# A change to a kernel

A Trainium2 kernel in Tile for eight cores. Each change is traced through the code before it is run; then its result is given, and at the end why.

## The inputs

From the reference program:

~~~python
kernel_name = 'mk_flamingo_gated_d1_seqx_r4_268c7f'
~~~

The reference program's inputs, by name, type and shape, before any split over the cores:

~~~text
x: bfloat16 [32, 128, 512]
ctx_2048: bfloat16 [32, 128, 512]
g_xattn: bfloat16 [1]
g_ffn: bfloat16 [1]
L0_xattn_q_w: bfloat16 [512, 512]
L0_xattn_q_b: bfloat16 [512]
L0_xattn_k_w: bfloat16 [512, 512]
L0_xattn_k_b: bfloat16 [512]
L0_xattn_v_w: bfloat16 [512, 512]
L0_xattn_v_b: bfloat16 [512]
L0_xattn_k_img_w: bfloat16 [512, 512]
L0_xattn_k_img_b: bfloat16 [512]
L0_xattn_v_img_w: bfloat16 [512, 512]
L0_xattn_v_img_b: bfloat16 [512]
L0_xattn_o_w: bfloat16 [512, 512]
L0_xattn_o_b: bfloat16 [512]
L0_xattn_norm_q_w: bfloat16 [512]
L0_xattn_norm_k_w: bfloat16 [512]
L0_xattn_norm_k_img_w: bfloat16 [512]
L0_ffn_gate_w: bfloat16 [512, 8]
L0_ffn_up_w: bfloat16 [512, 2048]
L0_ffn_down_w: bfloat16 [2048, 512]
L0_ffn_expert_weight: bfloat16 [512, 512]
L0_ffn_ln_gamma: bfloat16 [512]
L0_ffn_ln_beta: bfloat16 [512]
~~~

## The kernel

This version passes the check below.

~~~python
import concourse.bass as bass
import concourse.tile as tile
from concourse import mybir
from concourse.libnrt import (
    PhysicalAddress,
    get_dma_mask_from_physical,
    logical_to_physical_core_id,
)
from concourse.masks import make_identity
BF = mybir.dt.bfloat16
F32 = mybir.dt.float32
ACT = mybir.ActivationFunctionType
ALU = mybir.AluOpType
AX = mybir.AxisListType
ENG = mybir.EngineType
P = 128
D = 512
NB = 4
KC = 4
INTER = 2048
NI = INTER // P
def input_shard_spec():
    c8 = ("core_a", "core_b", "hbm")
    return {"x": (c8, None, None), "ctx_2048": (c8, None, None)}
def kernel(tc: tile.TileContext, ins: dict, outs: list) -> None:
    nc = tc.nc
    out = outs[0]
    pe, act, dve, pool, sp = nc.tensor, nc.scalar, nc.vector, nc.gpsimd, nc.sync
    with tc.tile_pool(name="const", bufs=1) as cst, tc.tile_pool(
        name="work", bufs=2
    ) as wk, tc.tile_pool(name="psum", bufs=1, space=bass.MemoryType.PSUM) as pp:
        def ps(name, tag):
            return pp.tile([P, 512], F32, tag=tag, name=name)
        def psb(name, tag):
            return pp.tile([P, 1024], BF, tag=tag, name=name)
        def ps2(name, tag):
            return pp.tile([P, 2, 512], F32, tag=tag, name=name)
        act.preload_act_table_set("natural_log_exp_and_others")
        ident = cst.tile([P, P], BF, name="ident")
        make_identity(nc, ident[:])
        ctx_s = wk.tile([P, NB, D], BF, name="ctx_s", tag="raw", bufs=4)
        x_s = cst.tile([P, NB, D], BF, name="x_s")
        wk_s = wk.tile([P, KC, D], BF, name="wk_s", tag="raw", bufs=4)
        wq_s = wk.tile([P, KC, D], BF, name="wq_s", tag="raw", bufs=4)
        wv_s = wk.tile([P, KC, D], BF, name="wv_s", tag="raw", bufs=4)
        wo_s = wk.tile([P, KC, D], BF, name="wo_s", tag="raw", bufs=4)
        we_s = cst.tile([P, KC, D], BF, name="we_s")
        up_s = cst.tile([P, KC, INTER], BF, name="up_s")
        dn_s = cst.tile([P, NI, D], BF, name="dn_s")
        gw_s = cst.tile([P, KC, 8], BF, name="gw_s")
        vec = cst.tile([20, P], BF, name="vec")
        bo_row = cst.tile([1, D], BF, name="bo_row")
        gam_b = cst.tile([P, D], BF, name="gam_b")
        bet_b = cst.tile([P, D], BF, name="bet_b")
        g_b = cst.tile([P, 2], BF, name="g_b")
        def wview(w):
            return w[:, :].rearrange("(k p) c -> p k c", p=P)
        def ldvec(q, i, n):
            q.dma_start(
                out=vec[4 * i : 4 * i + 4, :],
                in_=ins["L0_xattn_" + n][:].rearrange("(k p) -> k p", p=P),
            )
        xv = ins["x"][:, :, :].rearrange("b p c -> p b c")
        cxv = ins["ctx_2048"][:, :, :].rearrange("b p c -> p b c")
        wkv = wview(ins["L0_xattn_k_img_w"])
        sp.dma_start(out=ctx_s[:, 0:2], in_=cxv[:, 0:2])
        act.dma_start(out=wk_s[:, 0:2], in_=wkv[:, 0:2])
        sp.dma_start(out=ctx_s[:, 2:4], in_=cxv[:, 2:4])
        act.dma_start(out=wk_s[:, 2:4], in_=wkv[:, 2:4])
        ldvec(sp, 0, "q_b")
        ldvec(act, 1, "k_img_b")
        ldvec(sp, 2, "norm_q_w")
        ldvec(act, 3, "norm_k_img_w")
        ldvec(sp, 4, "v_img_b")
        sp.dma_start(out=x_s[:, 0:2], in_=xv[:, 0:2])
        sp.dma_start(out=x_s[:, 2:4], in_=xv[:, 2:4])
        sp.dma_start(out=wq_s[:], in_=wview(ins["L0_xattn_q_w"]))
        sp.dma_start(out=g_b[:, 0:1], in_=ins["g_xattn"][:].partition_broadcast(P))
        sp.dma_start(out=g_b[:, 1:2], in_=ins["g_ffn"][:].partition_broadcast(P))
        sp.dma_start(out=wv_s[:], in_=wview(ins["L0_xattn_v_img_w"]))
        sp.dma_start(out=bo_row[:], in_=ins["L0_xattn_o_b"][:].unsqueeze(0))
        sp.dma_start(out=wo_s[:], in_=wview(ins["L0_xattn_o_w"]))
        sp.dma_start(out=gam_b[:], in_=ins["L0_ffn_ln_gamma"][:].partition_broadcast(P))
        sp.dma_start(out=bet_b[:], in_=ins["L0_ffn_ln_beta"][:].partition_broadcast(P))
        upv = ins["L0_ffn_up_w"][:, :].rearrange("(k p) i -> p k i", p=P)
        for h in range(2):
            sp.dma_start(out=up_s[:, 2 * h : 2 * h + 2], in_=upv[:, 2 * h : 2 * h + 2])
        sp.dma_start(out=gw_s[:], in_=wview(ins["L0_ffn_gate_w"]))
        sp.dma_start(out=we_s[:], in_=wview(ins["L0_ffn_expert_weight"]))
        dnv = wview(ins["L0_ffn_down_w"])
        for h in range(2):
            sp.dma_start(out=dn_s[:, 8 * h : 8 * h + 8], in_=dnv[:, 8 * h : 8 * h + 8])
        onesms = cst.tile([P, P], BF, name="onesms")
        dve.memset(onesms[:], 1.0 / D)
        ones32 = cst.tile([P, 32], BF, name="ones32")
        dve.memset(ones32[:], 1.0)
        ones_row = cst.tile([1, P], BF, name="ones_row")
        dve.memset(ones_row[:], 1.0)
        eps5 = cst.tile([P, 1], F32, name="eps5")
        dve.memset(eps5[:], 1e-5)
        eps6 = cst.tile([P, 1], F32, name="eps6")
        dve.memset(eps6[:], 1e-6)
        selc = cst.tile([P, 4], F32, name="selc")
        dve.tensor_reduce(
            out=selc[:], in_=ident[:].rearrange("p (j t) -> p t j", t=32)[:, 0:4, :], axis=AX.X, op=ALU.add
        )
        sel = cst.tile([P, 4, P], BF, name="sel")
        for g in range(4):
            dve.tensor_copy(out=sel[:, g, :], in_=selc[:, g : g + 1].to_broadcast([P, P]))
        mneg = [cst.tile([P, 4, 32], BF, name=f"mneg{b}") for b in range(NB)]
        for b in range(NB):
            dve.memset(mneg[b][:], 0.0)
        tg = cst.tile([P, 2], F32, name="tg")
        tge = cst.tile([P, 2], F32, name="tge")
        cv = cst.tile([P, 20], F32, name="cv")
        bq, bk, nq, nk, bv = (cv[:, 4 * i : 4 * i + 4] for i in range(5))
        wprod = cst.tile([P, 4], F32, name="wprod")
        wbk = cst.tile([P, 4], F32, name="wbk")
        bvrep = cst.tile([P, KC, P], BF, name="bvrep")
        def evac(eng, o, i):
            if eng is act:
                act.copy(out=o, in_=i)
            else:
                eng.tensor_copy(out=o, in_=i)
        def TR(dst, src, k2, tag, eng):
            t = psb("tp", tag)
            for kk in range(2):
                for r in range(4):
                    k = 2 * k2 + kk
                    pe.transpose(
                        out=t[:, kk * 512 + r * P : kk * 512 + (r + 1) * P],
                        in_=src[:, r, k * P : (k + 1) * P],
                        identity=ident[:],
                    )
            evac(eng, dst[:, 2 * k2 : 2 * k2 + 2, :], t[:].rearrange("p (a b) -> p a b", a=2))
        def stats(src, mv):
            st = wk.tile([P, 6], F32, name="bnst", tag="bnst", bufs=4)
            dve.bn_stats(out=st[:], in_=src)
            dve.bn_aggr(out=mv, in_=st[:])
        def rsqrt(o, i, eps, tag):
            t = wk.tile(list(i.shape), F32, name="lnt", tag=tag, bufs=1)
            act.activation(out=t[:], in_=i, func=ACT.Ln, bias=eps)
            act.activation(out=o, in_=t[:], func=ACT.Exp, scale=-0.5)
        def wkt(name):
            return wk.tile([P, KC, D], BF, name=name, tag="T", bufs=4)
        ctxT, wkT, xnT, wqT = wkt("ctxT"), wkt("wkT"), wkt("xnT"), wkt("wqT")
        kT = cst.tile([P, 4, D], BF, name="kT")
        qT = cst.tile([P, 4, D], BF, name="qT")
        class Proj:
            def __init__(self, nm, wT, rhsT, bias, ev_scale, ev_bias, dstT, mstag):
                self.nm, self.wT, self.rhsT, self.bias = nm, wT, rhsT, bias
                self.ev_scale, self.ev_bias, self.dstT, self.mstag = ev_scale, ev_bias, dstT, mstag
                self.pre = wk.tile([P, 4, D], BF, name=nm + "pre", tag="qkpre", bufs=2)
                self.sq = {}
                self.bank = {}
            def mm(self, ob):
                if ob % 2 == 0:
                    self.bank[ob // 2] = ps2(self.nm + "p", ("s", "st")[ob // 2])
                pq = self.bank[ob // 2][:, ob % 2, :]
                for k in range(KC):
                    pe.matmul(
                        pq, self.wT[:, k, ob * P : (ob + 1) * P], self.rhsT[:, k, :],
                        start=(k == 0), stop=(k == KC - 1),
                    )
                sq = self.sq[ob] = wk.tile([P, D], BF, name=self.nm + "sq", tag="qksq", bufs=3)
                act.activation(out=sq[:], in_=pq, func=ACT.Square, bias=self.bias[:, ob : ob + 1])
                if self.ev_scale is None:
                    act.activation(
                        out=self.pre[:, ob, :], in_=pq, func=ACT.Identity, bias=self.ev_bias[:, ob : ob + 1]
                    )
                else:
                    act.activation(
                        out=self.pre[:, ob, :], in_=pq, func=ACT.Identity, bias=self.ev_bias[:, ob : ob + 1],
                        scale=self.ev_scale[:, ob : ob + 1],
                    )
            def ms(self, ob):
                if ob == 0:
                    self.pms = ps(self.nm + "ms", self.mstag)
                pe.matmul(self.pms[:], onesms[:], self.sq[ob][:], start=(ob == 0), stop=(ob == 3))
            def fin(self):
                self.r = wk.tile([P, D], BF, name=self.nm + "r", tag="qkr")
                rsqrt(self.r[:], self.pms[:], eps6[:], "lnqk")
            def mul(self, ob):
                dve.tensor_tensor(out=self.dstT[:, ob, :], in0=self.pre[:, ob, :], in1=self.r[:], op=ALU.mult)
        with tc.manual_schedule(engines={ENG.PE, ENG.DVE, ENG.Activation}):
            TR(ctxT, ctx_s, 0, "t", dve)
            TR(ctxT, ctx_s, 1, "po", act)
            TR(wkT, wk_s, 0, "ps", dve)
            TR(wkT, wk_s, 1, "m", act)
            pvec = psb("pvec", "t")
            pe.transpose(out=pvec[:, 0:20], in_=vec[:], identity=ident[0:20, 0:20])
            dve.tensor_copy(out=cv[:], in_=pvec[:, 0:20])
            dve.scalar_tensor_tensor(
                out=wprod[:], in0=nq, scalar=float(32 ** -0.5), in1=nk, op0=ALU.mult, op1=ALU.mult
            )
            dve.tensor_tensor(out=wbk[:], in0=wprod[:], in1=bk, op=ALU.mult)
            mv1 = cst.tile([P, NB, 2], F32, name="mv1")
            rs1 = cst.tile([P, NB], F32, name="rs1")
            xn = cst.tile([P, NB, D], BF, name="xn")
            K = Proj("k", wkT, ctxT, bk, wprod, wbk, kT, "po")
            Q = Proj("q", wqT, xnT, bq, None, bq, qT, "po")
            K.mm(0)
            for b in range(NB):
                stats(x_s[:, b, :], mv1[:, b, :])
            nm1 = cst.tile([P, NB], F32, name="nm1")
            dve.tensor_scalar(out=nm1[:], in0=mv1[:, :, 0], scalar1=-1.0, scalar2=None, op0=ALU.mult)
            K.mm(1)
            rsqrt(rs1[:], mv1[:, :, 1], eps5[:], "lns")
            for b in range(NB):
                pool.tensor_scalar(
                    out=xn[:, b, :], in0=x_s[:, b, :], scalar1=nm1[:, b : b + 1], scalar2=rs1[:, b : b + 1],
                    op0=ALU.add, op1=ALU.mult,
                )
            K.ms(0)
            K.mm(2)
            K.ms(1)
            TR(wqT, wq_s, 0, "ps", dve)
            K.mm(3)
            K.ms(2)
            TR(wqT, wq_s, 1, "m", dve)
            TR(xnT, xn, 0, "t", dve)
            K.ms(3)
            TR(xnT, xn, 1, "ps", dve)
            Q.mm(0)
            K.fin()
            for ob in range(4):
                K.mul(ob)
            Q.mm(1)
            Q.ms(0)
            Q.mm(2)
            Q.ms(1)
            wvT = wkt("wvT")
            TR(wvT, wv_s, 0, "t", dve)
            Q.mm(3)
            Q.ms(2)
            TR(wvT, wv_s, 1, "m", dve)
            Q.ms(3)
            V = cst.tile([P, NB, D], BF, name="V")
            def VP(b, tag, eng):
                pv = ps("pv", tag)
                for k in range(KC):
                    pe.matmul(
                        pv[:], ctxT[:, k, b * P : (b + 1) * P], wvT[:, k, :], start=(k == 0), stop=(k == KC - 1)
                    )
                evac(eng, V[:, b, :], pv[:])
            Q.fin()
            for ob in range(4):
                Q.mul(ob)
            VP(0, "ps", act)
            VP(1, "t", act)
            act.activation(out=tge[:], in_=g_b[:], func=ACT.Exp, scale=2.0)
            dve.tensor_scalar(out=tge[:], in0=tge[:], scalar1=1.0, scalar2=None, op0=ALU.add)
            dve.reciprocal(out=tge[:], in_=tge[:])
            dve.tensor_scalar(out=tg[:], in0=tge[:], scalar1=-2.0, scalar2=1.0, op0=ALU.mult, op1=ALU.add)
            for k in range(KC):
                pool.tensor_copy(out=bvrep[:, k, :], in_=bv[:, k : k + 1].to_broadcast([P, P]))
            woT = wkt("woT")
            brep = cst.tile([P, D], F32, name="brep")
            gam2 = cst.tile([P, D], BF, name="gam2")
            bet2 = cst.tile([P, D], BF, name="bet2")
            x1b = cst.tile([P, NB, D], F32, name="x1b")
            xn2T = cst.tile([P, KC, D], BF, name="xn2T")
            st_ = {}
            def S(u):
                b, jp = divmod(u, 2)
                bs = slice(b * P, (b + 1) * P)
                s = st_["s", u] = ps2("s", "s")
                for g in range(4):
                    for jj in range(2):
                        j = 2 * jp + jj
                        rows = slice(32 * j, 32 * j + 32)
                        pe.matmul(
                            s[:, jj, g * P : (g + 1) * P], qT[rows, g, bs], kT[rows, g, bs],
                            start=True, stop=True, tile_position=(32 * j, 0),
                        )
            def MX(u):
                b, jp = divmod(u, 2)
                dve.tensor_reduce(
                    out=mneg[b][:, 2 * jp : 2 * jp + 2, 0:4],
                    in_=st_["s", u][:].rearrange("p a (g k) -> p a g k", g=4),
                    axis=AX.X, op=ALU.max, negate=True,
                )
            def M(u):
                b, jp = divmod(u, 2)
                rows = slice(64 * jp, 64 * jp + 64)
                pm = psb("pm", "t")
                pe.transpose(
                    out=pm[:, 0:P], in_=mneg[b][:].rearrange("p j t -> p (j t)"), identity=ident[:]
                )
                mT = st_["mT", u] = wk.tile([P, P], BF, name="mT", tag="mT")
                act.copy(out=mT[rows, :], in_=pm[rows, 0:P])
            def ST(u):
                b, jp = divmod(u, 2)
                bs = slice(b * P, (b + 1) * P)
                if jp == 0:
                    st_["PT", b] = wk.tile([P, 4, D], BF, name="PT", tag="qkpre", bufs=2)
                st = ps2("st", "st")
                mT = st_["mT", u]
                for g in range(4):
                    for jj in range(2):
                        j = 2 * jp + jj
                        rows = slice(32 * j, 32 * j + 32)
                        pe.matmul(
                            st[:, jj, g * P : (g + 1) * P], kT[rows, g, bs], qT[rows, g, bs],
                            start=True, stop=False, tile_position=(32 * j, 0),
                        )
                    for jj in range(2):
                        j = 2 * jp + jj
                        rows = slice(32 * j, 32 * j + 32)
                        pe.matmul(
                            st[:, jj, g * P : (g + 1) * P], sel[rows, g, :], mT[rows, :],
                            start=False, stop=True, tile_position=(32 * j, 0),
                        )
                act.activation(out=st_["PT", b][:, 2 * jp : 2 * jp + 2, :], in_=st[:], func=ACT.Exp)
            def PV(u):
                b, jp = divmod(u, 2)
                if jp == 0:
                    st_["psm", b] = ps("psm", "ps")
                    st_["po", b] = ps("po", "po")
                psm, po, PT = st_["psm", b], st_["po", b], st_["PT", b]
                for jj in range(2):
                    j = 2 * jp + jj
                    rows = slice(32 * j, 32 * j + 32)
                    pe.matmul(psm[rows, :], ones32[:], PT[:, j, :], start=True, stop=True, tile_position=(0, 32 * j))
                for g in range(4):
                    for jj in range(2):
                        j = 2 * jp + jj
                        h = 4 * g + j
                        rows = slice(32 * j, 32 * j + 32)
                        pe.matmul(
                            po[rows, g * P : (g + 1) * P], V[:, b, h * 32 : h * 32 + 32],
                            PT[:, j, g * P : (g + 1) * P], start=True, stop=True, tile_position=(0, 32 * j),
                        )
            def N1(b):
                rsum = st_["rsum", b] = wk.tile([P, D], F32, name="rsum", tag="rsum")
                act.activation(out=rsum[:], in_=st_["psm", b][:], func=ACT.Ln)
                act.activation(out=rsum[:], in_=rsum[:], func=ACT.Exp, scale=-1.0)
                xb = st_["xb", b] = wk.tile([P, D], F32, name="xb", tag="xb")
                pool.tensor_tensor(out=xb[:], in0=x_s[:, b, :], in1=brep[:], op=ALU.add)
            def N2(b):
                aT = st_["aT", b] = wk.tile([P, D], BF, name="aT", tag="aT")
                dve.tensor_tensor(out=aT[:], in0=st_["po", b][:], in1=st_["rsum", b][:], op=ALU.mult)
            def O(b):
                pout = st_["pout", b] = ps("pout", "m")
                aT = st_["aT", b]
                for g in range(4):
                    pe.matmul(pout[:], aT[:, g * P : (g + 1) * P], woT[:, g, :], start=(g == 0), stop=(g == 3))
            def X1(b):
                x1 = st_["x1", b] = wk.tile([P, D], F32, name="x1", tag="x1")
                dve.scalar_tensor_tensor(
                    out=x1[:], in0=st_["pout", b][:], scalar=tg[:, 0:1], in1=st_["xb", b][:],
                    op0=ALU.mult, op1=ALU.add,
                )
                mv = wk.tile([P, 2], F32, name="mv2", tag="mv2")
                nm = wk.tile([P, 1], F32, name="nm2", tag="nm2")
                rs = wk.tile([P, 1], F32, name="rs2", tag="rs2")
                stats(x1[:], mv[:])
                dve.tensor_scalar(out=nm[:], in0=mv[:, 0:1], scalar1=-1.0, scalar2=None, op0=ALU.mult)
                rsqrt(rs[:], mv[:, 1:2], eps5[:], "lnx")
                xn2 = st_["xn2", b] = wk.tile([P, D], BF, name="xn2", tag="xn2")
                pool.tensor_scalar(
                    out=xn2[:], in0=x1[:], scalar1=nm[:], scalar2=rs[:], op0=ALU.add, op1=ALU.mult
                )
                pool.tensor_tensor(out=x1b[:, b, :], in0=x1[:], in1=bet2[:], op=ALU.add)
            def X2(b, eng, tag="t"):
                xn2 = st_["xn2", b]
                t = psb("tp2", tag)
                for k in range(KC):
                    pe.transpose(out=t[:, k * P : (k + 1) * P], in_=xn2[:, k * P : (k + 1) * P], identity=ident[:])
                evac(eng, xn2T[:, :, b * P : (b + 1) * P], t[:, 0:512].rearrange("p (k q) -> p k q", k=KC))
            fin = cst.tile([P, NB, D], BF, name="fin")
            recv = cst.tile([P, NB, 7, D], BF, name="recv")
            hT = cst.tile([P, NI, D], BF, name="hT")
            sc = cst.tile([P, NB], F32, name="sc")
            def UP(half, i0, n, tag):
                hs = slice(half * 256, half * 256 + 256)
                ph = pp.tile([P, n, 256], F32, tag=tag, name="ph")
                for ii in range(n):
                    i = i0 + ii
                    for k in range(KC):
                        pe.matmul(
                            ph[:, ii, :], up_s[:, k, i * P : (i + 1) * P], xn2T[:, k, hs],
                            start=(k == 0), stop=(k == KC - 1),
                        )
                rl = wk.tile([P, n, 256], BF, name="rl", tag="rl", bufs=2)
                act.activation(out=rl[:], in_=ph[:], func=ACT.Relu)
                dve.tensor_tensor(out=hT[:, i0 : i0 + n, hs], in0=rl[:], in1=rl[:], op=ALU.mult)
            def GE(b, tg1, tg2):
                bs = slice(b * P, (b + 1) * P)
                pg = ps("pg", tg1)
                for k in range(KC):
                    pe.matmul(pg[:, 0:8], xn2T[:, k, bs], gw_s[:, k, :], start=(k == 0), stop=(k == KC - 1))
                m8 = wk.tile([P, 8], F32, name="m8", tag="m8")
                dve.max(out=m8[:], in_=pg[:, 0:8])
                dve.tensor_tensor(out=sc[:, b : b + 1], in0=m8[:, 0:1], in1=m8[:, 1:2], op=ALU.add)
                py = ps("py", tg2)
                for k in range(KC):
                    pe.matmul(py[:], xn2T[:, k, bs], we_s[:, k, :], start=(k == 0), stop=(k == KC - 1))
                ysb = st_["ysb", b] = wk.tile([P, D], F32, name="ysb", tag="ysb")
                act.activation(out=ysb[:], in_=py[:], func=ACT.Copy, scale=sc[:, b : b + 1])
            def DN(b, tag):
                bs = slice(b * P, (b + 1) * P)
                pd = st_["pd", b] = ps("pd", tag)
                for i in range(NI):
                    pe.matmul(pd[:], hT[:, i, bs], dn_s[:, i, :], start=(i == 0), stop=(i == NI - 1))
            def FIN(b):
                y = wk.tile([P, D], F32, name="y", tag="y")
                dve.tensor_tensor(out=y[:], in0=st_["pd", b][:], in1=st_["ysb", b][:], op=ALU.add)
                mv = wk.tile([P, 2], F32, name="mv3", tag="mv3")
                rs = wk.tile([P, 1], F32, name="rs3", tag="rs3")
                stats(y[:], mv[:])
                rsqrt(rs[:], mv[:, 1:2], eps5[:], "lny")
                dve.scalar_tensor_tensor(
                    out=y[:], in0=y[:], scalar=mv[:, 0:1], in1=gam2[:], op0=ALU.subtract, op1=ALU.mult
                )
                dve.scalar_tensor_tensor(
                    out=fin[:, b, :], in0=y[:], scalar=rs[:], in1=x1b[:, b, :], op0=ALU.mult, op1=ALU.add
                )
            S(0)
            MX(0)
            TR(woT, wo_s, 0, "m", act)
            M(0)
            S(1)
            MX(1)
            TR(woT, wo_s, 1, "po", act)
            ST(0)
            pbias = ps("pbias", "m")
            for k in range(KC):
                pe.matmul(pbias[:], bvrep[:, k, :], woT[:, k, :], start=(k == 0), stop=False)
            pe.matmul(pbias[:], ones_row[:], bo_row[:], start=False, stop=True)
            act.activation(out=brep[:], in_=pbias[:], func=ACT.Copy, scale=tg[:, 0:1])
            pool.tensor_scalar(
                out=gam2[:], in0=gam_b[:], scalar1=tg[:, 1:2], scalar2=1.0, op0=ALU.mult, op1=ALU.mult
            )
            pool.tensor_scalar(
                out=bet2[:], in0=bet_b[:], scalar1=tg[:, 1:2], scalar2=1.0, op0=ALU.mult, op1=ALU.mult
            )
            M(1)
            S(2)
            MX(2)
            VP(2, "m", dve)
            ST(1)
            PV(0)
            M(2)
            S(3)
            MX(3)
            VP(3, "m", dve)
            PV(1)
            ST(2)
            N1(0)
            M(3)
            S(4)
            N2(0)
            MX(4)
            ST(3)
            PV(2)
            O(0)
            X1(0)
            M(4)
            S(5)
            MX(5)
            PV(3)
            ST(4)
            N1(1)
            X2(0, dve)
            M(5)
            S(6)
            N2(1)
            MX(6)
            ST(5)
            PV(4)
            O(1)
            X1(1)
            M(6)
            S(7)
            MX(7)
            PV(5)
            ST(6)
            N1(2)
            X2(1, dve)
            M(7)
            N2(2)
            UP(0, 0, 4, "s")
            ST(7)
            PV(6)
            O(2)
            X1(2)
            UP(0, 4, 2, "t")
            PV(7)
            N1(3)
            UP(0, 6, 4, "st")
            N2(3)
            X2(2, dve)
            O(3)
            X1(3)
            UP(0, 10, 4, "s")
            UP(0, 14, 2, "m")
            X2(3, dve)
            GE(0, "t", "po")
            DN(0, "ps")
            GE(1, "t", "m")
            FIN(0)
            DN(1, "po")
            UP(1, 0, 4, "s")
            FIN(1)
            UP(1, 4, 4, "st")
            UP(1, 8, 4, "s")
            UP(1, 12, 4, "st")
            GE(2, "t", "m")
            GE(3, "t", "ps")
            DN(2, "po")
            FIN(2)
            DN(3, "s")
            FIN(3)
        outv = out[:, :, :].rearrange("(r b) p c -> p b r c", r=8)
        with tc.collective(replica_groups=[list(range(8))], shared_outs=[recv[:]], sems=NB) as cc:
            for b in range(NB):
                for arm in tc.SwitchCoreId([ENG.Pool, ENG.SP], n=128):
                    base = arm.logical - arm.logical % 8
                    rank = arm.logical % 8
                    phys = [logical_to_physical_core_id(base + r) for r in range(8)]
                    tgt = PhysicalAddress.from_phys(phys[0])
                    if rank == 0:
                        if b == 0:
                            cc.wait_entry_barrier(synchronizes=[])
                        inc = sum(bin(get_dma_mask_from_physical(phys[r], phys[0])).count("1") for r in range(1, 8))
                        cc.wait_inc(cc.sems[b], inc, acquire=[recv[:, b]])
                        sp.dma_start(out=outv[:, b, 0, :], in_=fin[:, b, :])
                        sp.dma_start(out=outv[:, b, 1:8, :], in_=recv[:, b])
                    else:
                        mask = get_dma_mask_from_physical(phys[rank], phys[0])
                        cc.remote_dma(
                            recv[:, b, rank - 1, :], fin[:, b, :], remote_sem=cc.sems[b],
                            dma_engine_mask=mask, pid=tgt.pnc, routing_id=tgt.rid,
                        )
~~~

## The check

Each version is built for the chip and then run in the instruction-level simulator with its race detector on. The run must end, and the outputs must be finite and agree with the reference within bounds. A version can fail by a data race, a semaphore race, a deadlock, NaN or inf, wrong values, a read of memory that it has not written, or a refusal by the build. The simulator fills memory that was never written with NaN and refuses most reads of bytes that still belong to an earlier tile. Tile gives a tile its slot at its first write; tiles of one tag take their slots in the order in which the code first writes them, while other ready work may be reordered; a deadlock over slots is found when the kernel is built. The race detector takes semaphore waits and drains, with what follows from them, as order. Queue order serves between TensorE's matmuls and transposes, except in the row-tile case below; on another engine it does not order a compute instruction's write after an earlier compute instruction's read, whatever the distance. It also counts as data races, when nothing orders them, two engines on one PSUM bank and 32-partition quadrant, reads included; two matmuls from different row tiles of one tiling mode into one bank and quadrant; and two Pool instructions in which different Q7 cores both read or both write the same 16 partitions, the cores being counted from each operand's start partition. A wait on an engine's compute instruction covers its earlier compute instructions. Most reads of SBUF or PSUM bytes last written under another tensor's name are refused, padding included.

## Change 1, to the kernel above

~~~diff
--- before.py
+++ after.py
@@ -38,9 +38,9 @@
         act.preload_act_table_set("natural_log_exp_and_others")
         ident = cst.tile([P, P], BF, name="ident")
         make_identity(nc, ident[:])
-        ctx_s = wk.tile([P, NB, D], BF, name="ctx_s", tag="raw", bufs=4)
         x_s = cst.tile([P, NB, D], BF, name="x_s")
         wk_s = wk.tile([P, KC, D], BF, name="wk_s", tag="raw", bufs=4)
+        ctx_s = wk.tile([P, NB, D], BF, name="ctx_s", tag="raw", bufs=4)
         wq_s = wk.tile([P, KC, D], BF, name="wq_s", tag="raw", bufs=4)
         wv_s = wk.tile([P, KC, D], BF, name="wv_s", tag="raw", bufs=4)
         wo_s = wk.tile([P, KC, D], BF, name="wo_s", tag="raw", bufs=4)
@@ -65,21 +65,21 @@
         wkv = wview(ins["L0_xattn_k_img_w"])
         sp.dma_start(out=ctx_s[:, 0:2], in_=cxv[:, 0:2])
         act.dma_start(out=wk_s[:, 0:2], in_=wkv[:, 0:2])
-        sp.dma_start(out=ctx_s[:, 2:4], in_=cxv[:, 2:4])
-        act.dma_start(out=wk_s[:, 2:4], in_=wkv[:, 2:4])
+        sp.dma_start(out=wk_s[:, 2:4], in_=wkv[:, 2:4])
+        act.dma_start(out=x_s[:, 0:2], in_=xv[:, 0:2])
         ldvec(sp, 0, "q_b")
         ldvec(act, 1, "k_img_b")
         ldvec(sp, 2, "norm_q_w")
         ldvec(act, 3, "norm_k_img_w")
         ldvec(sp, 4, "v_img_b")
-        sp.dma_start(out=x_s[:, 0:2], in_=xv[:, 0:2])
+        sp.dma_start(out=wq_s[:], in_=wview(ins["L0_xattn_q_w"]))
+        sp.dma_start(out=wv_s[:], in_=wview(ins["L0_xattn_v_img_w"]))
+        sp.dma_start(out=ctx_s[:, 2:4], in_=cxv[:, 2:4])
         sp.dma_start(out=x_s[:, 2:4], in_=xv[:, 2:4])
-        sp.dma_start(out=wq_s[:], in_=wview(ins["L0_xattn_q_w"]))
+        sp.dma_start(out=wo_s[:], in_=wview(ins["L0_xattn_o_w"]))
         sp.dma_start(out=g_b[:, 0:1], in_=ins["g_xattn"][:].partition_broadcast(P))
         sp.dma_start(out=g_b[:, 1:2], in_=ins["g_ffn"][:].partition_broadcast(P))
-        sp.dma_start(out=wv_s[:], in_=wview(ins["L0_xattn_v_img_w"]))
         sp.dma_start(out=bo_row[:], in_=ins["L0_xattn_o_b"][:].unsqueeze(0))
-        sp.dma_start(out=wo_s[:], in_=wview(ins["L0_xattn_o_w"]))
         sp.dma_start(out=gam_b[:], in_=ins["L0_ffn_ln_gamma"][:].partition_broadcast(P))
         sp.dma_start(out=bet_b[:], in_=ins["L0_ffn_ln_beta"][:].partition_broadcast(P))
         upv = ins["L0_ffn_up_w"][:, :].rearrange("(k p) i -> p k i", p=P)
@@ -133,6 +133,16 @@
                         identity=ident[:],
                     )
             evac(eng, dst[:, 2 * k2 : 2 * k2 + 2, :], t[:].rearrange("p (a b) -> p a b", a=2))
+        def TRh(dst, src, h, tag, eng):
+            t = psb("tp", tag)
+            for k in range(KC):
+                for r in range(2):
+                    pe.transpose(
+                        out=t[:, k * 256 + r * P : k * 256 + (r + 1) * P],
+                        in_=src[:, 2 * h + r, k * P : (k + 1) * P],
+                        identity=ident[:],
+                    )
+            evac(eng, dst[:, :, h * 256 : h * 256 + 256], t[:].rearrange("p (a b) -> p a b", a=KC))
         def stats(src, mv):
             st = wk.tile([P, 6], F32, name="bnst", tag="bnst", bufs=4)
             dve.bn_stats(out=st[:], in_=src)
@@ -142,51 +152,55 @@
             act.activation(out=t[:], in_=i, func=ACT.Ln, bias=eps)
             act.activation(out=o, in_=t[:], func=ACT.Exp, scale=-0.5)
         def wkt(name):
-            return wk.tile([P, KC, D], BF, name=name, tag="T", bufs=4)
+            return wk.tile([P, KC, D], BF, name=name, tag="T", bufs=6)
         ctxT, wkT, xnT, wqT = wkt("ctxT"), wkt("wkT"), wkt("xnT"), wkt("wqT")
         kT = cst.tile([P, 4, D], BF, name="kT")
         qT = cst.tile([P, 4, D], BF, name="qT")
         class Proj:
-            def __init__(self, nm, wT, rhsT, bias, ev_scale, ev_bias, dstT, mstag):
+            def __init__(self, nm, h, wT, rhsT, bias, ev_scale, ev_bias, dstT):
                 self.nm, self.wT, self.rhsT, self.bias = nm, wT, rhsT, bias
-                self.ev_scale, self.ev_bias, self.dstT, self.mstag = ev_scale, ev_bias, dstT, mstag
-                self.pre = wk.tile([P, 4, D], BF, name=nm + "pre", tag="qkpre", bufs=2)
-                self.sq = {}
-                self.bank = {}
-            def mm(self, ob):
-                if ob % 2 == 0:
-                    self.bank[ob // 2] = ps2(self.nm + "p", ("s", "st")[ob // 2])
-                pq = self.bank[ob // 2][:, ob % 2, :]
-                for k in range(KC):
-                    pe.matmul(
-                        pq, self.wT[:, k, ob * P : (ob + 1) * P], self.rhsT[:, k, :],
-                        start=(k == 0), stop=(k == KC - 1),
-                    )
-                sq = self.sq[ob] = wk.tile([P, D], BF, name=self.nm + "sq", tag="qksq", bufs=3)
-                act.activation(out=sq[:], in_=pq, func=ACT.Square, bias=self.bias[:, ob : ob + 1])
-                if self.ev_scale is None:
-                    act.activation(
-                        out=self.pre[:, ob, :], in_=pq, func=ACT.Identity, bias=self.ev_bias[:, ob : ob + 1]
-                    )
-                else:
-                    act.activation(
-                        out=self.pre[:, ob, :], in_=pq, func=ACT.Identity, bias=self.ev_bias[:, ob : ob + 1],
-                        scale=self.ev_scale[:, ob : ob + 1],
-                    )
-            def ms(self, ob):
-                if ob == 0:
-                    self.pms = ps(self.nm + "ms", self.mstag)
-                pe.matmul(self.pms[:], onesms[:], self.sq[ob][:], start=(ob == 0), stop=(ob == 3))
-            def fin(self):
-                self.r = wk.tile([P, D], BF, name=self.nm + "r", tag="qkr")
-                rsqrt(self.r[:], self.pms[:], eps6[:], "lnqk")
-            def mul(self, ob):
-                dve.tensor_tensor(out=self.dstT[:, ob, :], in0=self.pre[:, ob, :], in1=self.r[:], op=ALU.mult)
+                self.ev_scale, self.ev_bias, self.dstT = ev_scale, ev_bias, dstT
+                self.hs = slice(h * 256, h * 256 + 256)
+                self.pre = wk.tile([P, 4, 256], BF, name=nm + "pre", tag="qkpre", bufs=3)
+                self.sq = wk.tile([P, 4, 256], BF, name=nm + "sq", tag="qksq", bufs=2)
+            def mm(self, c, tag):
+                pq = ps(self.nm + "p", tag)
+                for oo in range(2):
+                    ob = 2 * c + oo
+                    for k in range(KC):
+                        pe.matmul(
+                            pq[:, oo * 256 : oo * 256 + 256], self.wT[:, k, ob * P : (ob + 1) * P],
+                            self.rhsT[:, k, self.hs], start=(k == 0), stop=(k == KC - 1),
+                        )
+                for oo in range(2):
+                    ob = 2 * c + oo
+                    src = pq[:, oo * 256 : oo * 256 + 256]
+                    act.activation(out=self.sq[:, ob, :], in_=src, func=ACT.Square, bias=self.bias[:, ob : ob + 1])
+                    if self.ev_scale is None:
+                        dve.tensor_scalar(
+                            out=self.pre[:, ob, :], in0=src, scalar1=self.ev_bias[:, ob : ob + 1], scalar2=None,
+                            op0=ALU.add,
+                        )
+                    else:
+                        dve.tensor_scalar(
+                            out=self.pre[:, ob, :], in0=src, scalar1=self.ev_scale[:, ob : ob + 1],
+                            scalar2=self.ev_bias[:, ob : ob + 1], op0=ALU.mult, op1=ALU.add,
+                        )
+            def ms(self, tag):
+                pms = ps(self.nm + "ms", tag)
+                for ob in range(4):
+                    pe.matmul(pms[:, 0:256], onesms[:], self.sq[:, ob, :], start=(ob == 0), stop=(ob == 3))
+                self.r = wk.tile([P, 256], BF, name=self.nm + "r", tag="qkr")
+                rsqrt(self.r[:], pms[:, 0:256], eps6[:], "lnqk")
+            def mul(self):
+                dve.tensor_tensor(
+                    out=self.dstT[:, :, self.hs], in0=self.pre[:],
+                    in1=self.r[:].unsqueeze(1).to_broadcast([P, 4, 256]), op=ALU.mult,
+                )
         with tc.manual_schedule(engines={ENG.PE, ENG.DVE, ENG.Activation}):
-            TR(ctxT, ctx_s, 0, "t", dve)
-            TR(ctxT, ctx_s, 1, "po", act)
-            TR(wkT, wk_s, 0, "ps", dve)
-            TR(wkT, wk_s, 1, "m", act)
+            TRh(ctxT, ctx_s, 0, "t", dve)
+            TR(wkT, wk_s, 0, "m", dve)
+            TR(wkT, wk_s, 1, "po", act)
             pvec = psb("pvec", "t")
             pe.transpose(out=pvec[:, 0:20], in_=vec[:], identity=ident[0:20, 0:20])
             dve.tensor_copy(out=cv[:], in_=pvec[:, 0:20])
@@ -195,46 +209,38 @@
             )
             dve.tensor_tensor(out=wbk[:], in0=wprod[:], in1=bk, op=ALU.mult)
             mv1 = cst.tile([P, NB, 2], F32, name="mv1")
+            nm1 = cst.tile([P, NB], F32, name="nm1")
             rs1 = cst.tile([P, NB], F32, name="rs1")
             xn = cst.tile([P, NB, D], BF, name="xn")
-            K = Proj("k", wkT, ctxT, bk, wprod, wbk, kT, "po")
-            Q = Proj("q", wqT, xnT, bq, None, bq, qT, "po")
-            K.mm(0)
-            for b in range(NB):
-                stats(x_s[:, b, :], mv1[:, b, :])
-            nm1 = cst.tile([P, NB], F32, name="nm1")
-            dve.tensor_scalar(out=nm1[:], in0=mv1[:, :, 0], scalar1=-1.0, scalar2=None, op0=ALU.mult)
-            K.mm(1)
-            rsqrt(rs1[:], mv1[:, :, 1], eps5[:], "lns")
-            for b in range(NB):
-                pool.tensor_scalar(
-                    out=xn[:, b, :], in0=x_s[:, b, :], scalar1=nm1[:, b : b + 1], scalar2=rs1[:, b : b + 1],
-                    op0=ALU.add, op1=ALU.mult,
-                )
-            K.ms(0)
-            K.mm(2)
-            K.ms(1)
-            TR(wqT, wq_s, 0, "ps", dve)
-            K.mm(3)
-            K.ms(2)
-            TR(wqT, wq_s, 1, "m", dve)
-            TR(xnT, xn, 0, "t", dve)
-            K.ms(3)
-            TR(xnT, xn, 1, "ps", dve)
-            Q.mm(0)
-            K.fin()
-            for ob in range(4):
-                K.mul(ob)
-            Q.mm(1)
-            Q.ms(0)
-            Q.mm(2)
-            Q.ms(1)
+            def LN1(h):
+                hb = slice(2 * h, 2 * h + 2)
+                for b in (2 * h, 2 * h + 1):
+                    stats(x_s[:, b, :], mv1[:, b, :])
+                dve.tensor_scalar(
+                    out=nm1[:, hb], in0=mv1[:, hb, 0], scalar1=-1.0, scalar2=None, op0=ALU.mult
+                )
+                rsqrt(rs1[:, hb], mv1[:, hb, 1], eps5[:], "lns")
+                for b in (2 * h, 2 * h + 1):
+                    pool.tensor_scalar(
+                        out=xn[:, b, :], in0=x_s[:, b, :], scalar1=nm1[:, b : b + 1], scalar2=rs1[:, b : b + 1],
+                        op0=ALU.add, op1=ALU.mult,
+                    )
+            K0 = Proj("k", 0, wkT, ctxT, bk, wprod, wbk, kT)
+            Q0 = Proj("q", 0, wqT, xnT, bq, None, bq, qT)
+            LN1(0)
+            K0.mm(0, "s")
+            K0.mm(1, "st")
+            TR(wqT, wq_s, 0, "m", act)
+            TR(wqT, wq_s, 1, "po", dve)
+            K0.ms("ps")
+            TRh(xnT, xn, 0, "t", dve)
+            K0.mul()
             wvT = wkt("wvT")
-            TR(wvT, wv_s, 0, "t", dve)
-            Q.mm(3)
-            Q.ms(2)
-            TR(wvT, wv_s, 1, "m", dve)
-            Q.ms(3)
+            TR(wvT, wv_s, 0, "m", act)
+            Q0.mm(0, "s")
+            Q0.mm(1, "st")
+            TR(wvT, wv_s, 1, "po", dve)
+            Q0.ms("ps")
             V = cst.tile([P, NB, D], BF, name="V")
             def VP(b, tag, eng):
                 pv = ps("pv", tag)
@@ -243,17 +249,11 @@
                         pv[:], ctxT[:, k, b * P : (b + 1) * P], wvT[:, k, :], start=(k == 0), stop=(k == KC - 1)
                     )
                 evac(eng, V[:, b, :], pv[:])
-            Q.fin()
-            for ob in range(4):
-                Q.mul(ob)
-            VP(0, "ps", act)
-            VP(1, "t", act)
-            act.activation(out=tge[:], in_=g_b[:], func=ACT.Exp, scale=2.0)
-            dve.tensor_scalar(out=tge[:], in0=tge[:], scalar1=1.0, scalar2=None, op0=ALU.add)
-            dve.reciprocal(out=tge[:], in_=tge[:])
-            dve.tensor_scalar(out=tg[:], in0=tge[:], scalar1=-2.0, scalar2=1.0, op0=ALU.mult, op1=ALU.add)
-            for k in range(KC):
-                pool.tensor_copy(out=bvrep[:, k, :], in_=bv[:, k : k + 1].to_broadcast([P, P]))
+            VP(0, "m", act)
+            Q0.mul()
+            LN1(1)
+            K1 = Proj("k", 1, wkT, ctxT, bk, wprod, wbk, kT)
+            Q1 = Proj("q", 1, wqT, xnT, bq, None, bq, qT)
             woT = wkt("woT")
             brep = cst.tile([P, D], F32, name="brep")
             gam2 = cst.tile([P, D], BF, name="gam2")
@@ -293,7 +293,7 @@
                 b, jp = divmod(u, 2)
                 bs = slice(b * P, (b + 1) * P)
                 if jp == 0:
-                    st_["PT", b] = wk.tile([P, 4, D], BF, name="PT", tag="qkpre", bufs=2)
+                    st_["PT", b] = wk.tile([P, 4, D], BF, name="PT", tag="PT")
                 st = ps2("st", "st")
                 mT = st_["mT", u]
                 for g in range(4):
@@ -335,12 +335,12 @@
                 rsum = st_["rsum", b] = wk.tile([P, D], F32, name="rsum", tag="rsum")
                 act.activation(out=rsum[:], in_=st_["psm", b][:], func=ACT.Ln)
                 act.activation(out=rsum[:], in_=rsum[:], func=ACT.Exp, scale=-1.0)
-                xb = st_["xb", b] = wk.tile([P, D], F32, name="xb", tag="xb")
-                pool.tensor_tensor(out=xb[:], in0=x_s[:, b, :], in1=brep[:], op=ALU.add)
             def N2(b):
                 aT = st_["aT", b] = wk.tile([P, D], BF, name="aT", tag="aT")
                 dve.tensor_tensor(out=aT[:], in0=st_["po", b][:], in1=st_["rsum", b][:], op=ALU.mult)
             def O(b):
+                xb = st_["xb", b] = wk.tile([P, D], F32, name="xb", tag="xb")
+                pool.tensor_tensor(out=xb[:], in0=x_s[:, b, :], in1=brep[:], op=ALU.add)
                 pout = st_["pout", b] = ps("pout", "m")
                 aT = st_["aT", b]
                 for g in range(4):
@@ -370,39 +370,47 @@
                 evac(eng, xn2T[:, :, b * P : (b + 1) * P], t[:, 0:512].rearrange("p (k q) -> p k q", k=KC))
             fin = cst.tile([P, NB, D], BF, name="fin")
             recv = cst.tile([P, NB, 7, D], BF, name="recv")
-            hT = cst.tile([P, NI, D], BF, name="hT")
             sc = cst.tile([P, NB], F32, name="sc")
-            def UP(half, i0, n, tag):
-                hs = slice(half * 256, half * 256 + 256)
-                ph = pp.tile([P, n, 256], F32, tag=tag, name="ph")
+            def UP(b, i0, n, tag):
+                bs = slice(b * P, (b + 1) * P)
+                ph = pp.tile([P, n, P], F32, tag=tag, name="ph")
+                if i0 == 0:
+                    st_["hT", b] = wkt("hT")
+                hT = st_["hT", b][:].rearrange("p k (j t) -> p (k j) t", t=P)
                 for ii in range(n):
                     i = i0 + ii
                     for k in range(KC):
                         pe.matmul(
-                            ph[:, ii, :], up_s[:, k, i * P : (i + 1) * P], xn2T[:, k, hs],
+                            ph[:, ii, :], up_s[:, k, i * P : (i + 1) * P], xn2T[:, k, bs],
                             start=(k == 0), stop=(k == KC - 1),
                         )
-                rl = wk.tile([P, n, 256], BF, name="rl", tag="rl", bufs=2)
+                rl = wk.tile([P, n, P], BF, name="rl", tag="rl", bufs=2)
                 act.activation(out=rl[:], in_=ph[:], func=ACT.Relu)
-                dve.tensor_tensor(out=hT[:, i0 : i0 + n, hs], in0=rl[:], in1=rl[:], op=ALU.mult)
-            def GE(b, tg1, tg2):
+                dve.tensor_tensor(out=hT[:, i0 : i0 + n, :], in0=rl[:], in1=rl[:], op=ALU.mult)
+            def GA(b, tag):
                 bs = slice(b * P, (b + 1) * P)
-                pg = ps("pg", tg1)
+                pg = ps("pg", tag)
                 for k in range(KC):
                     pe.matmul(pg[:, 0:8], xn2T[:, k, bs], gw_s[:, k, :], start=(k == 0), stop=(k == KC - 1))
                 m8 = wk.tile([P, 8], F32, name="m8", tag="m8")
                 dve.max(out=m8[:], in_=pg[:, 0:8])
                 dve.tensor_tensor(out=sc[:, b : b + 1], in0=m8[:, 0:1], in1=m8[:, 1:2], op=ALU.add)
-                py = ps("py", tg2)
+            def EX(b, tag):
+                bs = slice(b * P, (b + 1) * P)
+                py = ps("py", tag)
                 for k in range(KC):
                     pe.matmul(py[:], xn2T[:, k, bs], we_s[:, k, :], start=(k == 0), stop=(k == KC - 1))
-                ysb = st_["ysb", b] = wk.tile([P, D], F32, name="ysb", tag="ysb")
+                ysb = st_["ysb", b] = wk.tile([P, D], BF, name="ysb", tag="ysb", bufs=4)
                 act.activation(out=ysb[:], in_=py[:], func=ACT.Copy, scale=sc[:, b : b + 1])
-            def DN(b, tag):
+            def DN(b, tag, i0, n):
                 bs = slice(b * P, (b + 1) * P)
-                pd = st_["pd", b] = ps("pd", tag)
-                for i in range(NI):
-                    pe.matmul(pd[:], hT[:, i, bs], dn_s[:, i, :], start=(i == 0), stop=(i == NI - 1))
+                if i0 == 0:
+                    st_["pd", b] = ps("pd", tag)
+                hT = st_["hT", b][:].rearrange("p k (j t) -> p (k j) t", t=P)
+                for i in range(i0, i0 + n):
+                    pe.matmul(
+                        st_["pd", b][:], hT[:, i, :], dn_s[:, i, :], start=(i == 0), stop=(i == NI - 1)
+                    )
             def FIN(b):
                 y = wk.tile([P, D], F32, name="y", tag="y")
                 dve.tensor_tensor(out=y[:], in0=st_["pd", b][:], in1=st_["ysb", b][:], op=ALU.add)
@@ -416,101 +424,152 @@
                 dve.scalar_tensor_tensor(
                     out=fin[:, b, :], in0=y[:], scalar=rs[:], in1=x1b[:, b, :], op0=ALU.mult, op1=ALU.add
                 )
+            def PB():
+                act.activation(out=tge[:], in_=g_b[:], func=ACT.Exp, scale=2.0)
+                dve.tensor_scalar(out=tge[:], in0=tge[:], scalar1=1.0, scalar2=None, op0=ALU.add)
+                dve.reciprocal(out=tge[:], in_=tge[:])
+                dve.tensor_scalar(out=tg[:], in0=tge[:], scalar1=-2.0, scalar2=1.0, op0=ALU.mult, op1=ALU.add)
+                pbias = ps("pbias", "m")
+                for k in range(KC):
+                    pe.matmul(pbias[:], bvrep[:, k, :], woT[:, k, :], start=(k == 0), stop=False)
+                pe.matmul(pbias[:], ones_row[:], bo_row[:], start=False, stop=True)
+                act.activation(out=brep[:], in_=pbias[:], func=ACT.Copy, scale=tg[:, 0:1])
+                pool.tensor_scalar(
+                    out=gam2[:], in0=gam_b[:], scalar1=tg[:, 1:2], scalar2=1.0, op0=ALU.mult, op1=ALU.mult
+                )
+                pool.tensor_scalar(
+                    out=bet2[:], in0=bet_b[:], scalar1=tg[:, 1:2], scalar2=1.0, op0=ALU.mult, op1=ALU.mult
+                )
+            for k in range(KC):
+                pool.tensor_copy(out=bvrep[:, k, :], in_=bv[:, k : k + 1].to_broadcast([P, P]))
+            def k1ms():
+                K1.ms("t")
+                K1.mul()
+            def q1ms():
+                Q1.ms("t")
+                Q1.mul()
+            fillers = [
+                lambda: TRh(ctxT, ctx_s, 1, "t", dve),
+                lambda: VP(1, "m", act),
+                lambda: K1.mm(0, "m"),
+                lambda: TRh(xnT, xn, 1, "t", act),
+                lambda: K1.mm(1, "m"),
+                lambda: TR(woT, wo_s, 0, "t", act),
+                lambda: Q1.mm(0, "m"),
+                k1ms,
+                lambda: TR(woT, wo_s, 1, "t", dve),
+                lambda: Q1.mm(1, "m"),
+                PB,
+                q1ms,
+                lambda: VP(2, "m", act),
+                lambda: VP(3, "m", act),
+            ]
+            def F(n=1):
+                for _ in range(n):
+                    if fillers:
+                        fillers.pop(0)()
             S(0)
             MX(0)
-            TR(woT, wo_s, 0, "m", act)
+            F(3)
             M(0)
             S(1)
             MX(1)
-            TR(woT, wo_s, 1, "po", act)
+            F()
             ST(0)
-            pbias = ps("pbias", "m")
-            for k in range(KC):
-                pe.matmul(pbias[:], bvrep[:, k, :], woT[:, k, :], start=(k == 0), stop=False)
-            pe.matmul(pbias[:], ones_row[:], bo_row[:], start=False, stop=True)
-            act.activation(out=brep[:], in_=pbias[:], func=ACT.Copy, scale=tg[:, 0:1])
-            pool.tensor_scalar(
-                out=gam2[:], in0=gam_b[:], scalar1=tg[:, 1:2], scalar2=1.0, op0=ALU.mult, op1=ALU.mult
-            )
-            pool.tensor_scalar(
-                out=bet2[:], in0=bet_b[:], scalar1=tg[:, 1:2], scalar2=1.0, op0=ALU.mult, op1=ALU.mult
-            )
+            F(2)
             M(1)
             S(2)
             MX(2)
-            VP(2, "m", dve)
+            F()
             ST(1)
+            F()
             PV(0)
+            F()
             M(2)
             S(3)
             MX(3)
-            VP(3, "m", dve)
+            F()
+            ST(2)
             PV(1)
-            ST(2)
             N1(0)
+            N2(0)
+            F(2)
             M(3)
             S(4)
-            N2(0)
             MX(4)
-            ST(3)
-            PV(2)
             O(0)
             X1(0)
+            ST(3)
+            F()
+            PV(2)
             M(4)
             S(5)
             MX(5)
+            F()
+            ST(4)
             PV(3)
-            ST(4)
             N1(1)
+            N2(1)
             X2(0, dve)
+            UPc = [lambda b=b, c=c: UP(b, 4 * c, 4, "m") for b in range(2) for c in range(4)]
+            UPc[0]()
             M(5)
             S(6)
-            N2(1)
             MX(6)
-            ST(5)
-            PV(4)
             O(1)
             X1(1)
+            ST(5)
+            UPc[1]()
+            PV(4)
             M(6)
             S(7)
             MX(7)
+            GA(0, "t")
+            UPc[2]()
+            ST(6)
+            UPc[3]()
             PV(5)
-            ST(6)
             N1(2)
+            N2(2)
             X2(1, dve)
+            EX(0, "m")
             M(7)
-            N2(2)
-            UP(0, 0, 4, "s")
-            ST(7)
-            PV(6)
+            UP(1, 0, 4, "s")
             O(2)
             X1(2)
-            UP(0, 4, 2, "t")
+            ST(7)
+            GA(1, "t")
+            UP(1, 4, 4, "s")
+            PV(6)
+            UP(1, 8, 4, "m")
             PV(7)
             N1(3)
-            UP(0, 6, 4, "st")
             N2(3)
+            UP(1, 12, 4, "s")
             X2(2, dve)
+            EX(1, "st")
             O(3)
             X1(3)
-            UP(0, 10, 4, "s")
-            UP(0, 14, 2, "m")
+            DN(0, "ps", 0, 16)
+            FIN(0)
+            UP(2, 0, 4, "s")
             X2(3, dve)
-            GE(0, "t", "po")
-            DN(0, "ps")
-            GE(1, "t", "m")
-            FIN(0)
-            DN(1, "po")
-            UP(1, 0, 4, "s")
+            UP(2, 4, 4, "st")
+            UP(2, 8, 4, "m")
+            UP(2, 12, 4, "s")
+            DN(1, "po", 0, 16)
             FIN(1)
-            UP(1, 4, 4, "st")
-            UP(1, 8, 4, "s")
-            UP(1, 12, 4, "st")
-            GE(2, "t", "m")
-            GE(3, "t", "ps")
-            DN(2, "po")
+            GA(2, "t")
+            UP(3, 0, 4, "m")
+            UP(3, 4, 4, "st")
+            EX(2, "s")
+            GA(3, "t")
+            UP(3, 8, 4, "m")
+            UP(3, 12, 4, "st")
+            EX(3, "s")
+            DN(2, "ps", 0, 16)
             FIN(2)
-            DN(3, "s")
+            DN(3, "po", 0, 16)
             FIN(3)
         outv = out[:, :, :].rearrange("(r b) p c -> p b r c", r=8)
         with tc.collective(replica_groups=[list(range(8))], shared_outs=[recv[:]], sems=NB) as cc:
~~~

### Trace

**Step 1: the diff, hunk by hunk.**
- ctx_s's `tile()` line moves below wk_s's (tag raw, 4 slots).
- Loads are reordered; x_s[:, 0:2] goes to the ACT queue, wk_s[:, 2:4] to SP, and ctx_s[:, 2:4] and wo_s move.
- TRh is new: a transpose of one half into an SBUF T tile through a one-bank bf16 tile.
- Tag T goes from 4 to 6 slots. Proj becomes half-width (256 columns): qkpre 3×2 KiB, qksq 2×2 KiB, `pre` now on DVE, one broadcast multiply.
- The prologue is rewritten, with LN1 per half; bvrep, tg and pbias move.
- PT gets its own tag. xb moves from N1 to O.
- The hT constant becomes four T tiles; UP works per b; GE splits into GA and EX; ysb is bf16 with 4 slots; DN takes a range.
- PB, `fillers` and F are added, and the main sequence is reordered.

**Step 2: the raw slots.** Five tiles share four slots. First writes in code order are ctx_s, wk_s, wq_s, wv_s, wo_s, so moving the `tile()` line changes nothing. wo_s needs one release. wk_s is last read by `TR(wkT, wk_s, 1, "po", act)`, near the start of PE's order. Suppose instead the slot had to be ctx_s's: its last reader is `TRh(ctxT, ctx_s, 1, "t", dve)`, filler 1. wo_s is first needed at filler 6. Does filler 1 need anything queued behind wo_s on SP? ctx_s[:, 2:4] and x_s[:, 2:4] are issued before wo_s, while g_b and bo_row behind it are first needed by PB, filler 11. Either choice makes progress.

**Step 3: TRh's indices.** For h=1, k=3, r=1 it writes t columns 896..1023 from src[:, 3, 384:512]. The evacuation views t as 4×256 and writes dst[:, :, 256:512]. So dst[:, 3, 384:512] receives block 3, as TR would place it. The tile is 1024 bf16, one 2 KiB bank.

**Step 4: Proj's arithmetic and PSUM.** In `mm`, ob=2c and 2c+1 occupy columns 0..255 and 256..511 of one bank. The second group's `start` clears the bank's bits, but the first group has already stopped, and only bits are cleared, so its data stays. K gives pq·wprod + wprod·bk, the old value; Q gives pq + bq. The pointer scalars are F32 columns, `src` is the only PSUM tensor input, and outputs are SBUF.

Now ACT's Square and DVE's `tensor_scalar` read one bank. The Trainium skill's PSUM page counts even two reads by different engines on one bank and quadrant as a collision. Can they overlap? Both use the same tile `pq`, and Tile serializes any same-bank pair of two engines within a tensor, so a wait is generated. This closes through Tile's bank tracking, not through queue order.

`mul` reads pre [P,4,256] and r as [P,1,256] broadcast to [P,4,256], a zero-step middle dimension on an SBUF input; dst is [P,4,256].

**Step 5: Proj's slots.** qkpre's first writes are K0, Q0, K1, Q1. Q1's needs K0's slot, freed by `K0.mul()` in the prologue. For qksq, K1 needs K0's (freed at `K0.ms("ps")`) and Q1 needs Q0's (freed at `Q0.ms("ps")`). Both come before any filler.

**Step 6: the fillers, counted.** There are 14. F(3) after MX(0) takes 1-3; F() before ST(0) takes 4; F(2) takes 5-6; after MX(2) 7; after ST(1) 8; after PV(0) 9; after MX(3) 10; after N2(0) 11-12; after ST(3) 13; after MX(5) 14. All run. Are they early enough?
- S(0)..S(3) need b=0,1, that is kT/qT columns 0..255, from K0 and Q0.
- S(4) needs K1.mul (8) and Q1.mul (12): 12 runs directly before M(3), S(4).
- K1.mm (3, 5) needs ctxT's half 1 (filler 1); Q1.mm (7, 10) needs xnT's half 1 (4).
- PV(2) needs V[1] (2); PV(4) needs V[2] (13); PV(6) needs V[3] (14).
- O(0) reads woT (6, 9) and brep (11), and xb's add is now traced after PB. X1(0) reads tg and bet2, also from 11.

No consumer precedes its writer.

**Step 7: single-slot PSUM tags under the fixed order.** A new first write before the old tile's last read could lock.
- ps: K0.ms, Q0.ms, psm0 from PV(0) to N1(0), then PV(2); psm1 to N1(1), then PV(4); psm2 to N1(2), then PV(6); N1(3), then DN(0), FIN(0), DN(2).
- po: po0 to N2(0), then PV(2); N2(1) before PV(4), N2(2) before PV(6), N2(3) before DN(1), FIN(1), then DN(3).
- m: O(0) is read by X1(0) before filler 13 takes m; X1(1) precedes UPc[1]; X1(2) precedes UP(1,8); X1(3) precedes UP(2,8).
- s: MX(7) precedes UP(1,0); EX(2), EX(3) evacuate at once.
- st: ST(7)'s Exp precedes EX(1, "st").
- t: every user evacuates inside its own call.

None crosses.

**Step 8: hT in T.** The first six T tiles are ctxT, wkT, wqT, xnT, wvT, woT. hT0's first write is in UPc[0], after filler 14, so VP(3) has released ctxT and wvT, and Proj has released the other three. woT lives until O(3), before UP(2,0). Five free slots serve four hT tiles. The view `p (k j) t` merges strides 512 and 128, giving 16×128. DN(b) reads i=0..15 after UP wrote 0..3, 4..7, 8..11, 12..15 for that b; DN(0) follows UPc[3], and DN(3) follows UP(3,12).

**Step 9: the tail.** X2(b) precedes each UP, GA and EX of b. GA(b) precedes EX(b), which reads sc[:, b]. ysb has one slot per b; FIN adds fp32 PSUM to bf16 SBUF, a small rounding. `fin` the tile is no longer near a method of that name. The collective's lines are untouched.

**Step 10: LN1 and Pool.** LN1(1) writes nm1, rs1, mv1 columns 2..3 while Pool may still read columns 0..1: disjoint bytes. Pool operands all start at partition 0 and stay in SBUF. The moved bvrep copies read cv, written far earlier, and are traced before PB.

**Step 11: space.** Growth is T +8, PT +8, qksq +1 KiB; hT −16, qkpre −2, rl −2, and qkr and lnqk −1 each. The net is a shrink.

**Step 12: forecast.** No place traced leads to a fault. The riskiest new access is DVE and ACT reading one bank in Proj.mm, closed by both reads going through the one tile `pq = ps(self.nm + "p", tag)`, which Tile serializes. Next is the wo_s slot, closed by `TR(wkT, wk_s, 1, "po", act)`. A pass is expected.

Verdict before the run: it passes the check (chance of passing: 88 in 100).

### Result

The version passed the check.

## Why change 1 passed

A near version deadlocked:

~~~text
concourse.bass_interp.DeadlockException: Deadlock detected!
Tile wvT_309 (needed by I-319, InstTensorCopy from kernel.py::122) is waiting for a slot of tag 'T' of pool 'work' (bufs=4); all of that tag's slots are held by ctxT_180, wkT_181, wqT_183, xnT_182.
If the tiles on a line above must be live at the same time, raise bufs= for their tag or give some of them another tag.
Core 0, ins I-329, InstActivation from kernel.py::178 deadlocked waiting for instruction I-319, InstTensorCopy from kernel.py::122 to start in instruction I-329
[cut]
~~~

From that version to this one (the hunks that bear on the fault; 4 others are left out):

~~~diff
--- before.py
+++ after.py
@@ -153,5 +153,5 @@
             act.activation(out=o, in_=t[:], func=ACT.Exp, scale=-0.5)
         def wkt(name):
-            return wk.tile([P, KC, D], BF, name=name, tag="T", bufs=4)
+            return wk.tile([P, KC, D], BF, name=name, tag="T", bufs=6)
         ctxT, wkT, xnT, wqT = wkt("ctxT"), wkt("wkT"), wkt("xnT"), wkt("wqT")
         kT = cst.tile([P, 4, D], BF, name="kT")
@@ -371,9 +371,11 @@
             fin = cst.tile([P, NB, D], BF, name="fin")
             recv = cst.tile([P, NB, 7, D], BF, name="recv")
-            hT = cst.tile([P, NI, D], BF, name="hT")
             sc = cst.tile([P, NB], F32, name="sc")
             def UP(b, i0, n, tag):
                 bs = slice(b * P, (b + 1) * P)
                 ph = pp.tile([P, n, P], F32, tag=tag, name="ph")
+                if i0 == 0:
+                    st_["hT", b] = wkt("hT")
+                hT = st_["hT", b][:].rearrange("p k (j t) -> p (k j) t", t=P)
                 for ii in range(n):
                     i = i0 + ii
~~~

The likeliest break was tag `T`. The fixed PE/DVE/ACT order runs `TR(wvT, wv_s, 0, "m", act)` in the prologue, while all four earlier tiles still have readers among the fillers: ctxT in `VP(1)`..`VP(3)` (and half written by `TRh(ctxT, ctx_s, 1, "t", dve)`), wkT in `K1.mm`, xnT and wqT in `Q1.mm`. So wvT needs a fifth slot. woT, first written at filler 6, can follow wkT, whose last reader `K1.mm(1)` is filler 5. `tag="T", bufs=6` gives the fifth slot and one to spare.

The near version has `bufs=4`. Its message says wvT waits for a slot held by ctxT, wkT, wqT and xnT; the ACT instruction I-329 waits for I-319 to start (likely a `Square` of `Q0.mm` behind wvT's evacuation; the message does not name the source line's text). The releasing readers come later in that order, so no slot could come free.

The start kernel lived with four slots because `K.mm(3)`, wkT's last reader, precedes `TR(wvT, wv_s, 0, "t", dve)`, and `Q.mm(3)` precedes woT.

The new `wkt("hT")` tiles fit: at `UPc[0]`, after `VP(3)`, five of six slots are free for four hT tiles. The deciding rule, slots taken at first write in code order, is the check's; the message shows wvT waiting at such a write. A build-time deadlock gives no program for a chip.

The trace in hindsight. The forecast was right. Step 8 decided it: it listed the first six T tiles, ctxT, wkT, wqT, xnT, wvT, woT, against six slots, then five free ones for four hT tiles; the recount agrees. It did not spell out that wvT's prologue write makes the fifth slot compulsory, the point the near run shows, and step 12 ranked the shared bank and wo_s above it. The filler count in step 6 recounts to 14, and step 11's shrink to 5 KiB. The pass settles, at the build, the wo_s slot of step 2 and, for the simulator, the shared bank of step 4, which rested on Tile's tracking.

To carry over. When a projection is split so that half of it runs later among fillers, recount how many tiles of its operand tag are live at each new first write in the fixed engine order, and compare that with `bufs`.
